# A change to a kernel

A Trainium2 kernel in raw Bass. Each change is traced through the code before it is run; then its result is given, and at the end why.

## The reference

~~~python
import numpy as np
import jax
import jax.numpy as jnp
def _softmax(x, axis=-1):
    return jax.nn.softmax(x, axis=axis)
def _gelu(x):
    return jax.nn.gelu(x, approximate=True)
def _silu(x):
    return jax.nn.silu(x)
def _sigmoid(x):
    return jax.nn.sigmoid(x)
def _layernorm(x, axis=-1, eps=1e-05):
    m = jnp.mean(x, axis=axis, keepdims=True)
    v = jnp.var(x, axis=axis, keepdims=True)
    return (x - m) / jnp.sqrt(v + eps)
def _scatter_add(tgt, idx, src, axis=0):
    return tgt.at[idx].add(src)
def _segment_sum(src, seg, n):
    return jax.ops.segment_sum(src, seg, n)
kernel_name = 'mk_cond_resid_d2_seqx_r2_4a87ed'
def setup_inputs(seed: int=0):
    np.random.seed(seed)
    _w = jnp.asarray
    def _rec_inputs():
        import jax
        import jax.numpy as jnp
        _rk = jax.random.key(seed)
        x = -0.000125 + 0.9999 * jax.random.normal(jax.random.fold_in(_rk, 1), (4, 1024, 512), jnp.float32)
        _lenS = 1024 - jax.random.randint(jax.random.fold_in(_rk, 7), (4,), 0, max(1, 1024 // 4) + 1, jnp.int32)
        _lenS2 = 1024 - jax.random.randint(jax.random.fold_in(_rk, 8), (4,), 0, max(1, 1024 // 4) + 1, jnp.int32)
        cond_1024 = 0.00513981 + 1.0024 * jax.random.normal(jax.random.fold_in(_rk, 11), (4, 512), jnp.float32)
        return (x, cond_1024)
    x, cond_1024 = _rec_inputs()
    def _L0_cond_setup():
        import jax, jax.numpy as jnp
        import numpy as np
        IN_FEATURES = 512
        OUT_FEATURES = 512
        BATCH = 32
        SEQ = 512
        EPS = 1e-08
        key = jax.random.key(seed)
        k1, k2, k3 = jax.random.split(key, 3)
        Efou = jax.random.normal(k1, (BATCH, SEQ, IN_FEATURES), dtype=jnp.float32)
        y = jax.random.normal(k2, (BATCH, IN_FEATURES), dtype=jnp.float32)
        weight = jax.random.normal(k3, (IN_FEATURES, OUT_FEATURES), dtype=jnp.float32)
        return {'Efou': Efou, 'y': y, 'weight': weight}
    _L0_cond_all = _L0_cond_setup()
    _L0_cond_in = {k: v for k, v in _L0_cond_all.items() if k in ('weight',)}
    del _L0_cond_all
    def _L1_cond_setup():
        import jax, jax.numpy as jnp
        import numpy as np
        D, HS, HE, E, K = (512, 1024, 512, 8, 2)
        B, T = (4, 512)
        N_SHARED = 1
        key = jax.random.key(seed)
        ks = jax.random.split(key, 9)
        g = lambda k, shape, s: jax.random.normal(k, shape, jnp.float32) * s
        return {'x': g(ks[0], (B, T, D), 1.0), 't_emb': g(ks[1], (B, D), 1.0), 'router_W': g(ks[2], (2 * D, E), 0.01), 'router_bias': jnp.zeros((E,), jnp.float32), 'w1': g(ks[3], (D, HS), 0.02), 'w3': g(ks[4], (D, HS), 0.02), 'w2': g(ks[5], (HS, D), 0.02), 'W1e': g(ks[6], (E, D, HE), 0.02), 'W2e': g(ks[7], (E, HE, D), 0.02)}
    _L1_cond_all = _L1_cond_setup()
    _L1_cond_in = {k: v for k, v in _L1_cond_all.items() if k in ('router_W', 'router_bias', 'w1', 'w3', 'w2', 'W1e', 'W2e')}
    del _L1_cond_all
    return {'x': x, 'cond_1024': cond_1024, 'L0_cond_weight': _L0_cond_in['weight'], 'L1_cond_router_W': _L1_cond_in['router_W'], 'L1_cond_router_bias': _L1_cond_in['router_bias'], 'L1_cond_w1': _L1_cond_in['w1'], 'L1_cond_w3': _L1_cond_in['w3'], 'L1_cond_w2': _L1_cond_in['w2'], 'L1_cond_W1e': _L1_cond_in['W1e'], 'L1_cond_W2e': _L1_cond_in['W2e']}
def reference(x, cond_1024, L0_cond_weight, L1_cond_router_W, L1_cond_router_bias, L1_cond_w1, L1_cond_w3, L1_cond_w2, L1_cond_W1e, L1_cond_W2e):
    import jax
    import jax.numpy as jnp
    def _L0_cond_ref(Efou, y, weight):
        import jax, jax.numpy as jnp
        import numpy as np
        IN_FEATURES = 512
        OUT_FEATURES = 512
        BATCH = 32
        SEQ = 512
        EPS = 1e-08
        scale = 1.0 / np.sqrt(np.float32(weight.shape[0]))
        ys = y * scale
        d = jax.lax.rsqrt(jnp.einsum('bi,io->bo', ys * ys, weight * weight) + EPS)
        out = jnp.einsum('bsi,io->bso', Efou * ys[:, None, :], weight) * d[:, None, :]
        return out
    def _L1_cond_ref(x, t_emb, router_W, router_bias, w1, w3, w2, W1e, W2e):
        import jax, jax.numpy as jnp
        import numpy as np
        D, HS, HE, E, K = (512, 1024, 512, 8, 2)
        B, T = (4, 512)
        N_SHARED = 1
        Bb, Tt, C = x.shape
        xf = x.reshape(-1, C)
        tf = jnp.broadcast_to(t_emb[:, None, :], (Bb, Tt, C)).reshape(-1, C)
        N = xf.shape[0]
        shared = jax.nn.silu(xf @ w1) * (xf @ w3) @ w2
        s = jax.nn.sigmoid((jnp.concatenate([xf, tf], axis=-1) @ router_W).astype(jnp.float32))
        sel_scores = s + router_bias
        _, topk_idx = jax.lax.top_k(sel_scores, K)
        s_sel = jnp.take_along_axis(s, topk_idx, axis=1)
        denom = s_sel.sum(axis=1, keepdims=True)
        gates = jnp.where(denom > 1e-09, s_sel / (denom + 1e-09), 1.0 / K).astype(x.dtype)
        combine = jnp.zeros((N, E), x.dtype).at[jnp.arange(N)[:, None], topk_idx].add(gates)
        h = jax.nn.gelu(jnp.einsum('nc,ech->enh', xf, W1e), approximate=False)
        y = jnp.einsum('enh,ehc->enc', h, W2e)
        routed = jnp.einsum('ne,enc->nc', combine, y)
        return ((shared + routed) / (N_SHARED + K)).reshape(Bb, Tt, C)
    x = x + _L0_cond_ref(x, cond_1024, L0_cond_weight)
    x = x + _L1_cond_ref(x, cond_1024, L1_cond_router_W, L1_cond_router_bias, L1_cond_w1, L1_cond_w3, L1_cond_w2, L1_cond_W1e, L1_cond_W2e)
    return x
_drawn_inputs = setup_inputs
def setup_inputs(seed=0):
    import zlib
    import numpy as np
    out = dict(_drawn_inputs(seed))
    spreads = {'L1_cond_router_bias': (0.0, 0.769)}
    factors = {'L1_cond_router_W': 19.985}
    for name, (base, spread) in spreads.items():
        noise = np.random.default_rng([zlib.crc32(name.encode()), seed]).standard_normal(out[name].shape)
        drawn = base * np.exp(spread * noise) if base else spread * noise
        out[name] = jnp.asarray(drawn.astype(out[name].dtype))
    for name, factor in factors.items():
        out[name] = (out[name] * factor).astype(out[name].dtype)
    return out
~~~

## The kernel

This version passes the check below. Parts that the changes do not touch are left out, as marked.

~~~python
import numpy as np
import concourse.bass as bass
from concourse import mybir
from concourse.alu_op_type import AluOpType as ALU
from contextlib import ExitStack
FP32 = mybir.dt.float32
FP32R = mybir.dt.float32r
INT32 = mybir.dt.int32
ACT = mybir.ActivationFunctionType
AX = mybir.AxisListType
P = 128
BATCH, SEQ, D = 4, 1024, 512
TOK = BATCH * SEQ
DC = D // P
HS = 1024
HC = HS // P
HE = 512
E = 8
K = 2
BLK = 512
NBLK = TOK // BLK
SUB = BLK // P
NT = TOK // P
RING = 4
TILES = K * TOK // P + E - 1
PAIR = 2
PADDED = -(-TILES // PAIR) * PAIR
SLOTS = PADDED * P
TURNS = TILES // RING
PADROWS = P
EPS = 1e-8
THIRD = 1.0 / 3.0
PIECE = 1024
HALF = DC * D
EP = E * 2 * HALF // PIECE
WRING = 4
HRING = 2 * WRING
KIB = 1024
C_ID, C_TRI, C_ONE, C_THR, C_REV, C_TIX, C_END = 0, 128, 256, 384, 416, 424, 424 + TILES
def piece_at(n, hc):
# ... lines 41 to 47 left out
def shared_moe_kernel(nc, xT, w0, condT, router_w, router_b, shared_w, expert_w, consts, tokid, padslots, padrows, out):
    ctx = ExitStack()
    with ctx:
        base = -(-nc.sbuf_base // 128) * 128
        def sb(name, shape, dt, kib):
            return nc.alloc_sbuf_tensor_at(name, [P] + shape, dt, offset=base + int(kib * KIB))
        def sem(name):
            return ctx.enter_context(nc.semaphore(name))
# ... lines 56 to 66 left out
        xh = sb("xh", [2, DC, BLK], FP32R, 128)
        xl = sb("xl", [2, DC, BLK], FP32R, 112)
        xg = sb("xg", [RING, D], FP32, 144)
        xgth = sb("xgth", [2, DC, P], FP32R, 152)
        xgtl = sb("xgtl", [2, DC, P], FP32R, 156)
        hid = sb("hid", [2, HE], FP32, 128)
        hidth = sb("hidth", [2, DC, P], FP32R, 132)
        hidtl = sb("hidtl", [2, DC, P], FP32R, 136)
        ys = sb("ys", [RING, D], FP32, 176)
        xs = sb("xs", [2, PAIR, D], FP32, 192)
        x1tok = sb("x1tok", [2, SUB, D], FP32, 160)
        w0sq = sb("w0sq", [DC, D], FP32, 160)
        xres = sb("xres", [SUB, D], FP32, 160)
        outst = sb("outst", [SUB, D], FP32, 168)
        idrw = sb("idrw", [DC, P + E], FP32, 176)
        condp = sb("condp", [DC, BATCH, E], FP32, 179)
        logp = sb("logp", [NT, DC, E], FP32, 180)
        gh = sb("gh", [2, BLK], FP32R, 176)
        gl = sb("gl", [2, BLK], FP32R, 180)
        w0s = sb("w0s", [DC, D], FP32, 184)
        sil = sb("sil", [2, BLK], FP32, 184)
        gm = sb("gm", [2, BLK], FP32, 188)
        wraw = sb("wraw", [2, 1024], FP32, 192)
        rt = sb("rt", [8, NT * E], FP32, 192)
        at = [200.0]
        def small(name, shape, dt=FP32):
            n = 1
            for s in shape:
                n *= s
            t = sb(name, shape, dt, at[0])
            at[0] += -(-n * 4 // 32) * 32 / KIB
            assert base + at[0] * KIB <= nc.sbuf_usable_end
            return t
        cst = small("cst", [C_END])
# ... lines 101 to 105 left out
        modsq = small("modsq", [DC, BATCH])
        dvar = small("dvar", [DC, BATCH])
        dtmp = small("dtmp", [DC, BATCH])
        dsc = small("dsc", [DC, BATCH])
        rconst = small("rconst", [BATCH, E])
        score = small("score", [NT, E])
        tid = small("tid", [NT], INT32)
        rec = small("rec", [K, NT, 2], INT32)
        sadr = small("sadr", [K, NT], INT32)
        slot = small("slot", [PADDED, 2], INT32)
        turn_of = small("turn_of", [TILES], INT32)
        place_of = small("place_of", [TILES], INT32)
        loads = small("loads", [3, E], INT32)
        o8 = small("o8", [8, E])
        e8 = small("e8", [6, E])
        s32 = small("s32", [8, NT])
        pairs = [ctx.enter_context(nc.psum_tensor(f"banks{2 * i}", [P, 2, 512], FP32)) for i in range(4)]
        bank = [pairs[i // 2][:, i % 2, :] for i in range(8)]
        lin_ps, tok_ps, misc_ps = bank[0:2], pairs[1:3], bank[6]
        a_ps, b_ps, o_ps = bank[0:2], bank[2:4], bank[4:8]
        rank_ps = bank[0]
        xt_ps, h_ps, ht_ps, y_ps = bank[0:2], bank[2:4], bank[4:6], bank[6:8]
        def chunks(s):
            return tok_ps[s % 2][:, :, 0:2 * (P + E)].rearrange("p b (c n) -> p b c n", c=2)
        x1t_d = nc.dram_tensor("x1t_d", [NBLK, P, DC, BLK], FP32)
        x1_d = nc.dram_tensor("x1_d", [TOK + PADROWS, D], FP32)
        xs_d = nc.dram_tensor("xs_d", [SLOTS, D], FP32)
        we_d = nc.dram_tensor("we_d", [EP, P, 2, PIECE], FP32R)
        slots_d = nc.dram_tensor("slots_d", [SLOTS, 2], INT32)
        small_in = sem("small_in")
        cond_in = sem("cond_in")
        w0_in = [sem(f"w0_in{k}") for k in range(2)]
        pads_in = sem("pads_in")
        xin_in = [sem(f"xin_in{j}") for j in range(2)]
        wraw_in = [sem(f"wraw_in{j}") for j in range(2)]
        xh_ready, xl_ready = sem("xh_ready"), sem("xl_ready")
        wmh_ready, wml_ready = sem("wmh_ready"), sem("wml_ready")
        prep = sem("prep")
# ... lines 144 to 151 left out
        w_high, w_split = sem("w_high"), sem("w_split")
        logit_done, score_done = sem("logit_done"), sem("score_done")
        ab_done, sil_done = sem("ab_done"), sem("sil_done")
        gm_done = sem("gm_done")
        gh_ready, gl_ready = sem("gh_ready"), sem("gl_ready")
        down_done, o_done = sem("down_done"), sem("o_done")
        xres_in, out_stored = sem("xres_in"), sem("out_stored")
        step = sem("step")
        mask_done, rank_mm, rank_done = sem("mask_done"), sem("rank_mm"), sem("rank_done")
        sadr_done, listed, slots_in, tables_done = sem("sadr_done"), sem("listed"), sem("slots_in"), sem("tables_done")
        er_in = [sem(f"er_in{j}") for j in range(2)]
        eh_ready, el_ready = sem("eh_ready"), sem("el_ready")
        ehl_out = [sem(f"ehl_out{j}") for j in range(2)]
        we_in = [sem(f"we_in{i}") for i in range(HRING)]
        weights_in = sem("weights_in")
        rows_in = [sem(f"rows_in{j}") for j in range(2)]
        staged = [sem(f"staged{j}") for j in range(2)]
        xg_in = [sem(f"xg_in{j}") for j in range(2)]
        tx_done, th_done, mm1_done, mm2_done = sem("tx_done"), sem("th_done"), sem("mm1_done"), sem("mm2_done")
        xgth_done, hidth_done = sem("xgth_done"), sem("hidth_done")
        xgt_done, hid_done, hidt_done = sem("xgt_done"), sem("hid_done"), sem("hidt_done")
        ys_done = sem("ys_done")
        added = sem("added")
        block = ctx.enter_context(nc.Block())
        @block.sync
        def _(sp):
# ... lines 178 to 183 left out
                sp.dma_start(w0s[:, :, k * D // 2:(k + 1) * D // 2], w0[:, :, k * D // 2:(k + 1) * D // 2]).then_inc(w0_in[k], 16)
            sp.dma_start(rw[:, :, :], router_w).then_inc(small_in, 16)
            sp.dma_start(xin[:, 0], xT[0]).then_inc(xin_in[0], 16)
            sp.dma_start(cst[:, :], consts).then_inc(small_in, 16)
            sp.dma_start(rb[:, :], router_b).then_inc(small_in, 16)
            sp.dma_start(tid[:, :], tokid).then_inc(small_in, 16)
            sp.dma_start(xin[:, 1], xT[1]).then_inc(xin_in[1], 16)
            for j in range(2):
                sp.dma_start(wraw[:, j, :], shared_w[j]).then_inc(wraw_in[j], 16)
            sp.dma_start(slots_d[:, :].rearrange("(p t) c -> p (t c)", p=P), padslots).then_inc(pads_in, 16)
            sp.dma_start(x1_d[TOK:TOK + PADROWS, :], padrows).then_inc(pads_in, 16)
            sp.dma_start(out[TOK:TOK + PADROWS, :], padrows).then_inc(pads_in, 16)
            for n in range(NBLK):
                j = n % 2
                sp.wait_ge(xh_ready, 4 * n + 4)
                sp.wait_ge(x1t_done, 4 * n + 4 + 2)
                if n < NBLK - 2:
                    sp.dma_start(xin[:, j], xT[n + 2]).then_inc(xin_in[j], 16)
                else:
                    sp.wait_ge(x1t_out[j], 16 + 16)
# ... lines 204 to 215 left out
            def load_res(n):
                sp.wait_ge(o_done, 4 * n)
                sp.dma_start(xres[:, :, :], x1_d[bass.ds(n * BLK, BLK), :].rearrange("(s p) d -> p s d", p=P)).then_inc(xres_in, 16)
            def store_out(n):
                sp.wait_ge(o_done, 4 * n + 4)
                sp.dma_start(out[bass.ds(n * BLK, BLK), :].rearrange("(s p) d -> p s d", p=P), outst[:, :, :]).then_inc(out_stored, 16)
            def load_x1t(n, j):
                sp.wait_ge(xh_ready, 4 * (NBLK + n + 1))
                sp.wait_ge(xl_ready, 4 * (NBLK + n + 1))
                sp.dma_start(xin[:, j], x1t_d[bass.ds(n + 2, 1)].rearrange("a p c t -> p (a c) t")).then_inc(xin_in[j], 16)
            def move_piece(n, hc):
                q, _, half, j = piece_at(n, hc)
                if q + 1 < EP:
                    sp.wait_ge(ehl_out[1 - j], 16 * half + 16)
                    sp.dma_start(eraw[:, 1 - j, 1], expert_w[q + 1]).then_inc(er_in[1 - j], 16)
                sp.wait_ge(el_ready, q + 1)
                sp.dma_start(we_d[q].rearrange("p s n -> p (s n)").bitcast(FP32), ehl[:, j].bitcast(FP32)).then_inc(ehl_out[j], 16)
# ... lines 233 to 242 left out
            def table(row_, r, most):
                return sp.value_load(loads[0:1, row_, r:r + 1], min_val=0, max_val=most)
            def load_weight(i, e, place):
                sp.dma_start(we[:, place, i % 2].rearrange("p a h s c n -> p (a h) (s c n)").bitcast(FP32),
                             we_d[bass.ds(e * 4 + i % 2 * 2, 2)].rearrange("h p s n -> p h (s n)").bitcast(FP32)).then_inc(we_in[i % HRING], 16)
            def weight_loaded(i):
                sp.wait_ge(we_in[i % HRING], 16 * (i // HRING) + 16)
                sp.sem_inc(weights_in, 1)
            sp.wait_ge(tables_done, 3)
            first = [table(0, r, E - 1) for r in range(WRING)]
            for j in range(2):
                sp.wait_ge(ehl_out[j], 16 * EP // 2 + 16)
            load_weight(0, first[0], slice(0, 1))
            for n in (NBLK - 2, NBLK - 1):
                store_out(n - 1)
                load_res(n)
            weight_loaded(0)
            sp.wait_ge(ab_done, HC * NBLK)
            load_weight(1, first[0], slice(0, 1))
            store_out(NBLK - 1)
            weight_loaded(1)
            for i in range(2, HRING):
                load_weight(i, first[i // 2], slice(i // 2, i // 2 + 1))
                weight_loaded(i)
            for r in range(WRING, E):
                e, place, over = table(0, r, E - 1), table(1, r, WRING - 1), table(2, r, TILES)
                sp.wait_ge(mm2_done, over + 1)
                for i in (2 * r, 2 * r + 1):
                    load_weight(i, e, bass.ds(place, 1))
                    weight_loaded(i)
            sp.wait_ge(pads_in, 48)
            sp.wait_ge(out_stored, 16 * NBLK)
            sp.wait_ge(added, 16 * TILES)
        @block.tensor
        def _(pe):
            pe.sem_inc(lin_done, 1)
            pe.sem_inc(tok_done, 5)
            pe.sem_inc(mm2_done, 1)
            for o in range(DC):
                if o % 2 == 0:
# ... lines 283 to 287 left out
            def condition_logits():
                pe.wait_ge(prep, 5)
                pe.wait_ge(small_in, 64)
                for c in range(DC):
                    last = pe.matmul(misc_ps[:, 16:16 + BATCH * E], ones, condp[:, c].rearrange("p b e -> p (b e)"),
                                     start=(c == 0), stop=(c == DC - 1))
                last.then_inc(misc_done, 1)
# ... lines 295 to 348 left out
            def shared_block(n, j):
                for hc in range(HC):
                    up(n, hc, j)
                    if hc:
                        down(n, hc - 1)
                    else:
                        down(n - 1, HC - 1)
# ... lines 356 to 364 left out
            for hc in range(HC):
                if hc == 5:
                    pe.wait_ge(mask_done, 1)
                    pe.wait_ge(gm_done, HC + 4 + 1 + 2)
                    pe.matmul(rank_ps[:, 0:NT * E], tri, rt[:, 4, :], start=True, stop=True)
                    pe.matmul(rank_ps[:, NT * E:2 * NT * E], ones, rt[:, 4, :], start=True, stop=True).then_inc(rank_mm, 1)
                if hc == 6:
                    pe.wait_ge(rank_done, 1)
# ... lines 373 to 377 left out
            with pe.Fori(1, NBLK // 2) as h:
                for j in range(2):
                    shared_block(2 * h + j, j)
            def transpose_x(t, k, turn):
                if k % PAIR == 0:
                    pe.wait_ge(xg_in[k // PAIR % 2], 16 * turn + 16)
                pe.wait_ge(xgt_done, t + 1)
                for c in range(DC):
                    last = pe.transpose(xt_ps[k % 2][:, c * P:(c + 1) * P], xg[:, k % RING, c * P:(c + 1) * P], ident)
                last.then_inc(tx_done, 1)
            def transpose_h(t, k):
                pe.wait_ge(hid_done, t + 1 + 2)
                pe.wait_ge(hidt_done, t + 1)
                for c in range(DC):
                    last = pe.transpose(ht_ps[k % 2][:, c * P:(c + 1) * P], hid[:, k % 2, c * P:(c + 1) * P], ident)
                last.then_inc(th_done, 1)
            def product(ps, high, low, place, m):
                for c in range(DC):
                    w_hi, w_lo = (we[:, bass.ds(place, 1), m, c // 2, part, c % 2, :].rearrange("p a n -> p (a n)") for part in range(2))
                    pe.matmul(ps, high[:, c, :], w_hi, start=(c == 0), stop=False)
                    pe.matmul(ps, high[:, c, :], w_lo, start=False, stop=False)
                    last = pe.matmul(ps, low[:, c, :], w_hi, start=False, stop=(c == DC - 1))
                return last
            def expert_of(t):
                return (pe.value_load(turn_of[0:1, bass.ds(t, 1)], min_val=0, max_val=E - 1),
                        pe.value_load(place_of[0:1, bass.ds(t, 1)], min_val=0, max_val=WRING - 1))
            def matmul1(t, k):
                turn, place = expert_of(t)
                pe.wait_ge(weights_in, 2 * turn + 1)
                pe.wait_ge(xgt_done, t + 1 + 2)
                pe.wait_ge(hid_done, t + 1)
                product(h_ps[k % 2][:, :], xgth[:, k % 2], xgtl[:, k % 2], place, 0).then_inc(mm1_done, 1)
            def matmul2(t, k):
                turn, place = expert_of(t)
                pe.wait_ge(weights_in, 2 * turn + 2)
                pe.wait_ge(hidt_done, t + 1 + 2)
                pe.wait_ge(ys_done, t + 1)
                product(y_ps[k % 2][:, :], hidth[:, k % 2], hidtl[:, k % 2], place, 1).then_inc(mm2_done, 1)
            pe.wait_ge(tables_done, 3)
            pe.wait_ge(gm_done, HC * NBLK - 1 + 2)
            transpose_x(0, 0, 0)
# ... lines 419 to 439 left out
        def _(act):
            act.sem_inc(x1_done, 2)
            act.sem_inc(hid_done, 2)
            def x_high(j, c):
                act.activation(xh[:, j, c, :], xin[:, j, c, :], ACT.Copy).then_inc(xh_ready, 1)
            def weight_high(b):
                if b > 1:
                    act.wait_ge(lin_done, 2 * DC * (b - 1) + 1)
                for c in range(DC):
                    act.activation(wmh[:, b % 2, c, :], w0s[:, c, :], ACT.Copy,
                                   scale=mod[:, c, b:b + 1]).then_inc(wmh_ready, 1)
            def by_token(n, turn, j):
                act.wait_ge(x1_out[j], 16 * turn + 16)
                for s in range(SUB):
                    act.wait_ge(tok_done, 4 * n + s + 1 + 5)
# ... lines 455 to 458 left out
                act.wait_ge(x1_done, SUB * n + SUB + 2)
                act.dma_start(x1_d[bass.ds(n * BLK, BLK), :].rearrange("(s p) d -> p s d", p=P), x1tok[:, j]).then_inc(x1_out[j], 16)
            for k in range(2):
                act.wait_ge(w0_in[k], 16)
# ... lines 463 to 481 left out
            def w2_high(g):
                act.wait_ge(wraw_in[g % 2], 16 * ((HC + g) // 2) + 16)
                act.wait_ge(lin_done, DC * NBLK + 1)
                act.activation(w2h[:, 2 * g:2 * g + 2, :].rearrange("p b n -> p (b n)"), wraw[:, g % 2, :],
                               ACT.Copy).then_inc(w_high, 1)
# ... lines 487 to 489 left out
            def gate(n, hc):
                act.wait_ge(ab_done, HC * n + hc + 1)
                act.activation(sil[:, hc % 2, :], a_ps[hc % 2][:, :], ACT.Silu).then_inc(sil_done, 1)
            def hidden_high(n, hc):
                act.wait_ge(gm_done, HC * n + hc + 1 + 2)
                act.activation(gh[:, hc % 2, :], gm[:, hc % 2, :], ACT.Copy).then_inc(gh_ready, 1)
            def next_high(n, hc, j, turn):
                if hc == 2:
                    act.wait_ge(xin_in[(j + 1) % 2], 16 * turn + 16)
                    act.wait_ge(ab_done, HC * n)
                if 2 <= hc < 2 + DC:
                    x_high((j + 1) % 2, hc - 2)
            def piece_high(n, hc):
                if piece_at(n, hc):
                    _, half, _, j = piece_at(n, hc)
                    act.wait_ge(er_in[j], 16 * half + 16)
                    act.activation(ehl[:, j, 0], eraw[:, j, 1], ACT.Copy).then_inc(eh_ready, 1)
            def block_steps(n, j, turn, pieces=True):
                for hc in range(HC):
                    gate(n, hc)
                    if turn is not None:
                        next_high(n, hc, j, turn)
                    hidden_high(n, hc)
                    if pieces:
                        piece_high(n, hc)
# ... lines 515 to 519 left out
                    w2_high(1 + hc // 2)
                piece_high(0, hc)
            block_steps(1, 1, NBLK // 2 + 1)
            with act.Fori(1, NBLK // 2 - 1) as h:
                block_steps(2 * h, 0, NBLK // 2 + h)
                block_steps(2 * h + 1, 1, NBLK // 2 + h + 1)
            block_steps(NBLK - 2, 0, NBLK - 1, False)
            def load_rows(t, k, turn):
                j = k // PAIR % 2
                act.wait_ge(staged[j], 16 * turn + 16)
                act.dma_start(xg[:, k % RING:k % RING + PAIR, :],
                              xs_d[bass.ds(t * P, PAIR * P), :].rearrange("(t p) d -> p t d", p=P)).then_inc(xg_in[j], 16)
            act.wait_ge(xl_ready, DC * 2 * NBLK)
            load_rows(0, 0, 0)
            load_rows(PAIR, PAIR, 0)
            block_steps(NBLK - 1, 1, None, False)
            def take_x(t, k):
                act.wait_ge(tx_done, t + 1)
                act.activation(xgth[:, k % 2].rearrange("p c n -> p (c n)"), xt_ps[k % 2][:, :], ACT.Copy).then_inc(xgth_done, 1)
            def experts_step(t, k, turn, more=True, rows=True):
                act.wait_ge(mm1_done, t + 1)
                act.activation(hid[:, k % 2, :], h_ps[k % 2][:, :], ACT.Gelu).then_inc(hid_done, 1)
                if more:
# ... lines 543 to 554 left out
        def _(dve):
            steps = [0]
            def then(ins):
                steps[0] += 1
                ins.then_inc(step, 1)
                dve.wait_ge(step, steps[0])
# ... lines 561 to 565 left out
            dve.wait_ge(cond_in, 16)
            dve.tensor_scalar(mod[:, :, :], cnd[:, :, :], float(np.float32(1.0) / np.sqrt(np.float32(D))), None, ALU.mult).then_inc(prep, 1)
            dve.wait_ge(prep, 1)
            dve.tensor_tensor(modsq[:, :, :], mod[:, :, :], mod[:, :, :], ALU.mult).then_inc(prep, 1)
            for k in range(2):
                half = slice(k * D // 2, (k + 1) * D // 2)
                dve.wait_ge(w0_in[k], 16)
                dve.tensor_tensor(w0sq[:, :, half], w0s[:, :, half], w0s[:, :, half], ALU.mult).then_inc(prep, 1)
            def x_low(m, j, c):
                dve.wait_ge(xh_ready, DC * m + c + 1)
                dve.tensor_tensor(xl[:, j, c, :], xin[:, j, c, :], xh[:, j, c, :].bitcast(FP32), ALU.subtract).then_inc(xl_ready, 1)
            def weight_low(b, c):
                dve.wait_ge(wmh_ready, DC * b + c + 1)
                dve.scalar_tensor_tensor(wml[:, b % 2, c, :], w0s[:, c, :], mod[:, c, b:b + 1],
                                         wmh[:, b % 2, c, :].bitcast(FP32), ALU.mult, ALU.subtract).then_inc(wml_ready, 1)
            for c in range(DC):
                weight_low(0, c)
# ... lines 583 to 585 left out
            dve.tensor_tensor(condp[:, :, :, :], cnd[:, :, :].unsqueeze(3).to_broadcast([P, DC, BATCH, E]),
                              rw[:, DC:2 * DC, :].unsqueeze(2).to_broadcast([P, DC, BATCH, E]), ALU.mult).then_inc(prep, 1)
            dve.wait_ge(misc_done, 1)
            dve.tensor_scalar(dvar[:, :, :].rearrange("p c b -> p (c b)"), misc_ps[:, 0:DC * BATCH], EPS, None,
# ... lines 590 to 598 left out
            for n in range(NBLK):
                j = n % 2
                for o in range(DC):
# ... lines 602 to 606 left out
                    dve.scalar_tensor_tensor(x1t[:, j, o, :], lin_ps[o % 2][:, :], dsc[:, o, n // 2:n // 2 + 1],
                                             xin[:, j, o, :], ALU.mult, ALU.add).then_inc(x1t_done, 1)
                    if j == 0 and n + 2 < NBLK:
                        weight_low(n // 2 + 1, o)
# ... lines 611 to 613 left out
                w_hi = w13h[:, n].rearrange("p m c n -> p (m c n)").bitcast(FP32)
                dve.tensor_tensor(w13l[:, n].rearrange("p m c n -> p (m c n)"), wraw[:, j, :], w_hi, ALU.subtract).then_inc(w_split, 1)
            def w2_low(g):
                dve.wait_ge(w_high, HC + g + 1)
                dve.tensor_tensor(w2l[:, 2 * g:2 * g + 2, :].rearrange("p b n -> p (b n)"), wraw[:, g % 2, :],
                                  w2h[:, 2 * g:2 * g + 2, :].rearrange("p b n -> p (b n)").bitcast(FP32),
                                  ALU.subtract).then_inc(w_split, 1)
            w2_low(0)
            dve.wait_ge(misc_done, 2)
# ... lines 623 to 626 left out
            dve.tensor_tensor(score[:, :, :].rearrange("p (b t) e -> p b t e", b=BATCH),
                              score[:, :, :].rearrange("p (b t) e -> p b t e", b=BATCH),
                              rconst[:, :, :].unsqueeze(2).to_broadcast([P, BATCH, NT // BATCH, E]), ALU.add).then_inc(logit_done, 1)
            def product(n, hc):
                dve.wait_ge(sil_done, HC * n + hc + 1)
                dve.tensor_tensor(gm[:, hc % 2, :], sil[:, hc % 2, :], b_ps[hc % 2][:, :], ALU.mult).then_inc(gm_done, 1)
            def hidden_low(n, hc):
                dve.wait_ge(gh_ready, HC * n + hc + 1)
                dve.tensor_tensor(gl[:, hc % 2, :], gm[:, hc % 2, :], gh[:, hc % 2, :].bitcast(FP32), ALU.subtract).then_inc(gl_ready, 1)
            def output(n):
                dve.wait_ge(down_done, HC * (n + 1))
                dve.wait_ge(xres_in, 16 * (n + 1))
                dve.wait_ge(out_stored, 16 * n)
                for s in range(SUB):
                    dve.scalar_tensor_tensor(outst[:, s, :], o_ps[s][:, :], THIRD, xres[:, s, :], ALU.mult, ALU.add).then_inc(o_done, 1)
            def block_step(n, hc, j, more):
                product(n, hc)
                if more and 2 <= hc < 2 + DC:
                    x_low(NBLK + n + 1, (j + 1) % 2, hc - 2)
                hidden_low(n, hc)
            def row(r, shape=(NT, E), dt=None):
                v = rt[:, r, :] if dt is None else rt[:, r, :].bitcast(dt)
                return v.rearrange("p (a b) -> p a b", b=shape[1])
            def per_tile(v):
                return v.unsqueeze(2).to_broadcast([P, NT, E])
            def per_expert(v):
                return v.unsqueeze(1).to_broadcast([P, NT, E])
            SEL, KEY, CHOICE, MASK = 0, 1, (2, 3), 4
# ... lines 655 to 677 left out
            WITHIN, TOTAL, PING, PONG, POS = 0, 1, 5, 6, 7
            def scan_tiles():
                src = TOTAL
                for d, dst in ((1, PING), (2, PONG), (4, PING), (8, PONG), (16, PING)):
                    dve.tensor_copy(row(dst)[:, 0:d, :], row(src)[:, 0:d, :])
                    then(dve.tensor_tensor(row(dst)[:, d:NT, :], row(src)[:, d:NT, :], row(src)[:, 0:NT - d, :], ALU.add))
                    src = dst
            def first_slots():
                count = row(PING)[:, NT - 1, :]
                then(dve.tensor_tensor(row(PONG, (E, NT)), count.unsqueeze(2).to_broadcast([P, E, NT]),
                                       cst[:, C_THR:C_THR + NT].unsqueeze(1).to_broadcast([P, E, NT]), ALU.is_gt))
                then(dve.tensor_reduce(e8[:, 0, :], row(PONG, (E, NT)), AX.X, ALU.add))
                src = 0
                for d, dst in ((1, 1), (2, 2), (4, 1)):
                    dve.tensor_copy(e8[:, dst, 0:d], e8[:, src, 0:d])
                    then(dve.tensor_tensor(e8[:, dst, d:E], e8[:, src, d:E], e8[:, src, 0:E - d], ALU.add))
                    src = dst
                then(dve.tensor_tensor(e8[:, 3, :], e8[:, 1, :], e8[:, 0, :], ALU.subtract))
                then(dve.tensor_scalar(e8[:, 4, :], e8[:, 3, :], float(P), None, ALU.mult))
                then(dve.tensor_tensor(row(POS), row(PING), row(TOTAL), ALU.subtract))
                then(dve.tensor_tensor(row(POS), row(POS), row(WITHIN), ALU.add))
                then(dve.tensor_tensor(row(POS), row(POS), per_expert(e8[:, 4, :]), ALU.add))
            def slot_rows():
                for k in range(K):
                    pos = s32[:, 3, :].bitcast(INT32)
                    tile_, part = s32[:, 4, :].bitcast(INT32), s32[:, 5, :].bitcast(INT32)
                    then(dve.tensor_tensor(row(PONG), row(CHOICE[k]), row(POS), ALU.mult))
                    then(dve.tensor_reduce(s32[:, 0, :], row(PONG), AX.X, ALU.add))
                    then(dve.tensor_copy(pos, s32[:, 0, :]))
                    then(dve.tensor_single_scalar(tile_, pos, 7, ALU.logical_shift_right))
                    then(dve.tensor_single_scalar(part, pos, P - 1, ALU.bitwise_and))
                    dve.scalar_tensor_tensor(sadr[:, k, :], part, float(PADDED), tile_, ALU.mult, ALU.add).then_inc(sadr_done, 1)
            def turns():
                some, upto, place, last, turn = (o8[:, r, :] for r in (0, 1, 2, 3, 4))
                index = cst[:, C_TIX:C_TIX + E]
                then(dve.tensor_scalar(some, e8[:, 0, :], 0.5, None, ALU.is_gt))
                src = 0
                for d, dst in ((1, 2), (2, 3), (4, 1)):
                    dve.tensor_copy(o8[:, dst, 0:d], o8[:, src, 0:d])
                    then(dve.tensor_tensor(o8[:, dst, d:E], o8[:, src, d:E], o8[:, src, 0:E - d], ALU.add))
                    src = dst
                used = o8[:, 1, E - 1:E]
                then(dve.tensor_tensor(turn, index, upto, ALU.subtract))
                then(dve.tensor_scalar(turn, turn, used, None, ALU.add))
                then(dve.scalar_tensor_tensor(last, upto, -1.0, turn, ALU.add, ALU.subtract))
                then(dve.tensor_tensor(last, last, some, ALU.mult))
                then(dve.tensor_tensor(turn, turn, last, ALU.add))
                then(dve.tensor_scalar(last, index, used, None, ALU.min))
                then(dve.tensor_scalar(place, last, float(WRING), float(-WRING), ALU.is_ge, ALU.mult))
                then(dve.tensor_tensor(place, place, last, ALU.add))
                dve.tensor_copy(loads[:, 1, :], place)
                match = rt[:, PING, 0:E * E].rearrange("p (a b) -> p a b", b=E)
                def pick(row_, wanted, values):
                    then(dve.tensor_tensor(match, turn.unsqueeze(1).to_broadcast([P, E, E]),
                                           wanted.unsqueeze(2).to_broadcast([P, E, E]), ALU.is_equal))
                    then(dve.tensor_tensor(match, match, values.unsqueeze(1).to_broadcast([P, E, E]), ALU.mult))
                    then(dve.tensor_reduce(o8[:, 5, :], match, AX.X, ALU.add))
                    return dve.tensor_copy(loads[:, row_, :], o8[:, 5, :])
                then(pick(0, last, index))
                then(dve.tensor_scalar(last, last, float(-WRING), None, ALU.add))
                pick(2, last, e8[:, 1, :]).then_inc(tables_done, 1)
            def tile_tables():
                then(dve.tensor_scalar(o8[:, 7, :], o8[:, 0, :], -2.0 * TILES, 2.0 * TILES, ALU.mult, ALU.add))
                then(dve.tensor_tensor(o8[:, 7, :], o8[:, 7, :], e8[:, 1, :], ALU.add))
                then(dve.tensor_scalar(o8[:, 6, :], o8[:, 1, :], -1.0, None, ALU.add))
                cmp_ = rt[0:1, PING:PING + 3, :].rearrange("p a b -> p (a b)")[:, 0:TILES * E].rearrange("p (t e) -> p t e", e=E)
                then(dve.tensor_tensor(cmp_, o8[0:1, 7, :].unsqueeze(1).to_broadcast([1, TILES, E]),
                                       cst[0:1, C_TIX:C_TIX + TILES].unsqueeze(2).to_broadcast([1, TILES, E]), ALU.is_le))
                turn, place = rt[0:1, WITHIN, 0:TILES], rt[0:1, TOTAL, 0:TILES]
                then(dve.tensor_reduce(turn, cmp_, AX.X, ALU.add))
                then(dve.tensor_scalar(turn, turn, o8[0:1, 6, E - 1:E], None, ALU.min))
                dve.tensor_copy(turn_of[0:1, :], turn).then_inc(tables_done, 1)
                then(dve.tensor_scalar(place, turn, float(WRING), float(-WRING), ALU.is_ge, ALU.mult))
                dve.tensor_tensor(place_of[0:1, :], place, turn, ALU.add).then_inc(tables_done, 1)
            def piece_low(n, hc):
                if piece_at(n, hc):
                    q, _, _, j = piece_at(n, hc)
                    dve.wait_ge(eh_ready, q + 1)
                    dve.tensor_tensor(ehl[:, j, 1], eraw[:, j, 1], ehl[:, j, 0].bitcast(FP32), ALU.subtract).then_inc(el_ready, 1)
            for hc in range(HC):
                block_step(0, hc, 0, True)
# ... lines 759 to 768 left out
            for hc in range(HC):
# ... lines 770 to 772 left out
                if hc == 1:
                    dve.tensor_tensor(row(MASK), row(CHOICE[0]), row(CHOICE[1]), ALU.add).then_inc(mask_done, 1)
                    gates()
                if hc == 4:
                    dve.wait_ge(rank_mm, 1)
                    then(dve.tensor_copy(rt[:, WITHIN:TOTAL + 1, :].rearrange("p a b -> p (a b)"), rank_ps[:, :]))
                    dve.sem_inc(rank_done, 1)
                    scan_tiles()
                if hc == 5:
                    first_slots()
                if hc == 6:
                    slot_rows()
                if hc == 7:
                    turns()
                    tile_tables()
                piece_low(1, hc)
            with dve.Fori(1, NBLK // 2 - 1) as h:
                for j in range(2):
                    for hc in range(HC):
                        block_step(2 * h + j, hc, j, True)
                        if hc == 0:
                            output(2 * h + j - 1)
# ... lines 795 to 800 left out
            def take_x(t, k):
                dve.wait_ge(xgth_done, t + 1)
                dve.tensor_tensor(xgtl[:, k % 2].rearrange("p c n -> p (c n)"), xt_ps[k % 2][:, :],
                                  xgth[:, k % 2].rearrange("p c n -> p (c n)").bitcast(FP32), ALU.subtract).then_inc(xgt_done, 1)
            def take_h(t, k):
                dve.wait_ge(hidth_done, t + 1)
                dve.tensor_tensor(hidtl[:, k % 2].rearrange("p c n -> p (c n)"), ht_ps[k % 2][:, :],
                                  hidth[:, k % 2].rearrange("p c n -> p (c n)").bitcast(FP32), ALU.subtract).then_inc(hidt_done, 1)
            def take_y(t, k, reused=True):
                dve.wait_ge(mm2_done, t + 1 + 1)
                if reused:
                    dve.wait_ge(added, 16 * (t + 1 - RING))
                dve.tensor_scalar(ys[:, k % RING, :], y_ps[k % 2][:, :], slot[:, bass.ds(t, 1), 1].bitcast(FP32), None,
                                  ALU.mult).then_inc(ys_done, 1)
            take_x(0, 0)
            output(NBLK - 1)
            dve.wait_ge(slots_in, 16)
            take_x(1, 1)
            take_h(0, 0)
# ... lines 820 to 829 left out
            for t in range(RING * TURNS + 1, TILES):
                if t + 1 < TILES:
                    take_x(t + 1, t + 1)
                take_y(t - 1, t - 1)
                take_h(t, t)
            take_y(TILES - 1, TILES - 1)
        @block.gpsimd
        def _(pool):
            IO = bass.IndirectOffsetOnAxis
            pool.wait_ge(pads_in, 48)
            for k in range(K):
                pool.wait_ge(sadr_done, k + 1)
                for i in range(NT):
                    pool.indirect_dma_start(slots_d[:, :], IO(sadr[:, k, i:i + 1], 0), rec[:, k, i, :], None).then_inc(listed, 16)
            pool.wait_ge(listed, 16 * K * NT)
            pool.dma_start(slot[:, :, :], slots_d[:, :].rearrange("(p t) c -> p t c", p=P)).then_inc(slots_in, 16)
            pool.wait_ge(slots_in, 16)
            pool.wait_ge(tables_done, 3)
            for j in range(2):
                pool.wait_ge(x1_out[j], 16 * NBLK // 2 + 16)
            def store_rows(g):
                pool.wait_ge(rows_in[g % 2], 16 * PAIR * (g // 2 + 1))
                pool.dma_start(xs_d[g * PAIR * P:(g + 1) * PAIR * P, :].rearrange("(t p) d -> p t d", p=P),
                               xs[:, g % 2]).then_inc(staged[g % 2], 16)
            for g in range(PADDED // PAIR):
                if g >= 2:
                    pool.wait_ge(staged[g % 2], 16 * (g // 2))
                for k in range(PAIR):
                    t = g * PAIR + k
                    pool.indirect_dma_start(xs[:, g % 2, k, :], None, x1_d[:, :], IO(slot[:, t, 0:1], 0)).then_inc(rows_in[g % 2], 16)
                if g:
                    store_rows(g - 1)
            store_rows(PADDED // PAIR - 1)
            def scatter(t):
                pool.wait_ge(ys_done, t + 1 + 2)
                if t:
                    pool.wait_ge(added, 16 * t)
                pool.indirect_dma_start(out[:, :], IO(slot[:, t, 0:1], 0), ys[:, t % RING, :], None,
                                        compute_op=ALU.add).then_inc(added, 16)
            pool.wait_ge(out_stored, 16 * NBLK)
            for t in range(TILES):
                scatter(t)
def _by_partition(a, chunks):
    a = a.reshape(*a.shape[:-2], chunks, P, a.shape[-1])
    return np.ascontiguousarray(np.swapaxes(a, -3, -2))
# ... lines 875 to 886 left out
def kernel(**inputs):
# ... lines 888 to 910 left out
    args = {n: nc.dram_tensor(n, v.shape, mybir.dt.from_np(v.dtype), kind="ExternalInput").ap() for n, v in arrays.items()}
    out = nc.dram_tensor("out", (TOK + PADROWS, D), FP32, kind="ExternalOutput").ap()
# ... lines 913 to 916 left out
~~~

## The check

Each version is built for the chip and then run in the instruction-level simulator with its race detector on. The run must end, and the outputs must be finite and agree with the reference within bounds. A version can fail by a data race, a semaphore race, a deadlock, NaN or inf, wrong values, a read of memory that it has not written, or a refusal by the build. The simulator fills memory that was never written with NaN and refuses most reads of bytes that still belong to an earlier tile. The race detector takes semaphore waits and drains, with what follows from them, as order. Queue order serves between TensorE's matmuls and transposes, except in the row-tile case below; on another engine it does not order a compute instruction's write after an earlier compute instruction's read, whatever the distance. It also counts as data races, when nothing orders them, two engines on one PSUM bank and 32-partition quadrant, reads included; two matmuls from different row tiles of one tiling mode into one bank and quadrant; and two Pool instructions in which different Q7 cores both read or both write the same 16 partitions, the cores being counted from each operand's start partition. A wait on an engine's compute instruction covers its earlier compute instructions. Most reads of SBUF or PSUM bytes last written under another tensor's name are refused, padding included.

## Change 1, to the kernel above

~~~diff
--- before.py
+++ after.py
@@ -28,6 +28,8 @@
 SLOTS = PADDED * P
 TURNS = TILES // RING
 PADROWS = P
+ROW = D + 2
+XB = 4
 EPS = 1e-8
 THIRD = 1.0 / 3.0
 PIECE = 1024
@@ -73,7 +75,7 @@
         hidth = sb("hidth", [2, DC, P], FP32R, 132)
         hidtl = sb("hidtl", [2, DC, P], FP32R, 136)
         ys = sb("ys", [RING, D], FP32, 176)
-        xs = sb("xs", [2, PAIR, D], FP32, 192)
+        xrow = sb("xrow", [XB, ROW], FP32, 192)
         x1tok = sb("x1tok", [2, SUB, D], FP32, 160)
         w0sq = sb("w0sq", [DC, D], FP32, 160)
         xres = sb("xres", [SUB, D], FP32, 160)
@@ -88,7 +90,7 @@
         gm = sb("gm", [2, BLK], FP32, 188)
         wraw = sb("wraw", [2, 1024], FP32, 192)
         rt = sb("rt", [8, NT * E], FP32, 192)
-        at = [200.0]
+        at = [200.125]
         def small(name, shape, dt=FP32):
             n = 1
             for s in shape:
@@ -128,10 +130,10 @@
         def chunks(s):
             return tok_ps[s % 2][:, :, 0:2 * (P + E)].rearrange("p b (c n) -> p b c n", c=2)
         x1t_d = nc.dram_tensor("x1t_d", [NBLK, P, DC, BLK], FP32)
-        x1_d = nc.dram_tensor("x1_d", [TOK + PADROWS, D], FP32)
-        xs_d = nc.dram_tensor("xs_d", [SLOTS, D], FP32)
+        x1_d = nc.dram_tensor("x1_d", [TOK, D], FP32)
+        xs_d = nc.dram_tensor("xs_d", [SLOTS, ROW], FP32)
         we_d = nc.dram_tensor("we_d", [EP, P, 2, PIECE], FP32R)
-        slots_d = nc.dram_tensor("slots_d", [SLOTS, 2], INT32)
+        xs_rec = xs_d[:, D:ROW].rearrange("(t p) c -> p t c", p=P).bitcast(INT32)
         small_in = sem("small_in")
         cond_in = sem("cond_in")
         w0_in = [sem(f"w0_in{k}") for k in range(2)]
@@ -158,14 +160,15 @@
         xres_in, out_stored = sem("xres_in"), sem("out_stored")
         step = sem("step")
         mask_done, rank_mm, rank_done = sem("mask_done"), sem("rank_mm"), sem("rank_done")
-        sadr_done, listed, slots_in, tables_done = sem("sadr_done"), sem("listed"), sem("slots_in"), sem("tables_done")
+        sadr_done, slots_in, tables_done = sem("sadr_done"), sem("slots_in"), sem("tables_done")
         er_in = [sem(f"er_in{j}") for j in range(2)]
         eh_ready, el_ready = sem("eh_ready"), sem("el_ready")
         ehl_out = [sem(f"ehl_out{j}") for j in range(2)]
         we_in = [sem(f"we_in{i}") for i in range(HRING)]
         weights_in = sem("weights_in")
-        rows_in = [sem(f"rows_in{j}") for j in range(2)]
-        staged = [sem(f"staged{j}") for j in range(2)]
+        xrow_in = [sem(f"xrow_in{b}") for b in range(XB)]
+        xrow_out = [sem(f"xrow_out{b}") for b in range(XB)]
+        rec_put = sem("rec_put")
         xg_in = [sem(f"xg_in{j}") for j in range(2)]
         tx_done, th_done, mm1_done, mm2_done = sem("tx_done"), sem("th_done"), sem("mm1_done"), sem("mm2_done")
         xgth_done, hidth_done = sem("xgth_done"), sem("hidth_done")
@@ -190,8 +193,7 @@
             sp.dma_start(xin[:, 1], xT[1]).then_inc(xin_in[1], 16)
             for j in range(2):
                 sp.dma_start(wraw[:, j, :], shared_w[j]).then_inc(wraw_in[j], 16)
-            sp.dma_start(slots_d[:, :].rearrange("(p t) c -> p (t c)", p=P), padslots).then_inc(pads_in, 16)
-            sp.dma_start(x1_d[TOK:TOK + PADROWS, :], padrows).then_inc(pads_in, 16)
+            sp.dma_start(xs_rec, padslots.rearrange("p (t c) -> p t c", c=2)).then_inc(pads_in, 16)
             sp.dma_start(out[TOK:TOK + PADROWS, :], padrows).then_inc(pads_in, 16)
             for n in range(NBLK):
                 j = n % 2
@@ -249,6 +251,9 @@
                 sp.wait_ge(we_in[i % HRING], 16 * (i // HRING) + 16)
                 sp.sem_inc(weights_in, 1)
             sp.wait_ge(tables_done, 3)
+            for b in range(XB):
+                sp.wait_ge(xrow_out[b], 16 * (K * NT // XB))
+            sp.dma_start(slot[:, :, :], xs_rec).then_inc(slots_in, 16)
             first = [table(0, r, E - 1) for r in range(WRING)]
             for j in range(2):
                 sp.wait_ge(ehl_out[j], 16 * EP // 2 + 16)
@@ -270,7 +275,7 @@
                 for i in (2 * r, 2 * r + 1):
                     load_weight(i, e, bass.ds(place, 1))
                     weight_loaded(i)
-            sp.wait_ge(pads_in, 48)
+            sp.wait_ge(pads_in, 32)
             sp.wait_ge(out_stored, 16 * NBLK)
             sp.wait_ge(added, 16 * TILES)
         @block.tensor
@@ -526,10 +531,11 @@
             block_steps(NBLK - 2, 0, NBLK - 1, False)
             def load_rows(t, k, turn):
                 j = k // PAIR % 2
-                act.wait_ge(staged[j], 16 * turn + 16)
                 act.dma_start(xg[:, k % RING:k % RING + PAIR, :],
-                              xs_d[bass.ds(t * P, PAIR * P), :].rearrange("(t p) d -> p t d", p=P)).then_inc(xg_in[j], 16)
+                              xs_d[bass.ds(t * P, PAIR * P), 0:D].rearrange("(t p) d -> p t d", p=P)).then_inc(xg_in[j], 16)
             act.wait_ge(xl_ready, DC * 2 * NBLK)
+            for b in range(XB):
+                act.wait_ge(xrow_out[b], 16 * (K * NT // XB))
             load_rows(0, 0, 0)
             load_rows(PAIR, PAIR, 0)
             block_steps(NBLK - 1, 1, None, False)
@@ -699,14 +705,10 @@
                 then(dve.tensor_tensor(row(POS), row(POS), per_expert(e8[:, 4, :]), ALU.add))
             def slot_rows():
                 for k in range(K):
-                    pos = s32[:, 3, :].bitcast(INT32)
-                    tile_, part = s32[:, 4, :].bitcast(INT32), s32[:, 5, :].bitcast(INT32)
                     then(dve.tensor_tensor(row(PONG), row(CHOICE[k]), row(POS), ALU.mult))
                     then(dve.tensor_reduce(s32[:, 0, :], row(PONG), AX.X, ALU.add))
-                    then(dve.tensor_copy(pos, s32[:, 0, :]))
-                    then(dve.tensor_single_scalar(tile_, pos, 7, ALU.logical_shift_right))
-                    then(dve.tensor_single_scalar(part, pos, P - 1, ALU.bitwise_and))
-                    dve.scalar_tensor_tensor(sadr[:, k, :], part, float(PADDED), tile_, ALU.mult, ALU.add).then_inc(sadr_done, 1)
+                    then(dve.tensor_copy(sadr[:, k, :], s32[:, 0, :]))
+                    dve.sem_inc(sadr_done, 1)
             def turns():
                 some, upto, place, last, turn = (o8[:, r, :] for r in (0, 1, 2, 3, 4))
                 index = cst[:, C_TIX:C_TIX + E]
@@ -836,30 +838,27 @@
         @block.gpsimd
         def _(pool):
             IO = bass.IndirectOffsetOnAxis
-            pool.wait_ge(pads_in, 48)
-            for k in range(K):
-                pool.wait_ge(sadr_done, k + 1)
-                for i in range(NT):
-                    pool.indirect_dma_start(slots_d[:, :], IO(sadr[:, k, i:i + 1], 0), rec[:, k, i, :], None).then_inc(listed, 16)
-            pool.wait_ge(listed, 16 * K * NT)
-            pool.dma_start(slot[:, :, :], slots_d[:, :].rearrange("(p t) c -> p t c", p=P)).then_inc(slots_in, 16)
-            pool.wait_ge(slots_in, 16)
-            pool.wait_ge(tables_done, 3)
+            def load_row(q):
+                pool.dma_start(xrow[:, q % XB, 0:D], x1_d[q % NT * P:(q % NT + 1) * P, :]).then_inc(xrow_in[q % XB], 16)
+            def put_row(q):
+                k, i, b = q // NT, q % NT, q % XB
+                pool.wait_ge(xrow_in[b], 16 * (q // XB) + 16)
+                pool.tensor_copy(xrow[:, b, D:ROW].bitcast(INT32), rec[:, k, i, :]).then_inc(rec_put, 1)
+                pool.wait_ge(rec_put, q + 1)
+                pool.indirect_dma_start(xs_d[:, :], IO(sadr[:, k, i:i + 1], 0), xrow[:, b, :], None).then_inc(xrow_out[b], 16)
             for j in range(2):
                 pool.wait_ge(x1_out[j], 16 * NBLK // 2 + 16)
-            def store_rows(g):
-                pool.wait_ge(rows_in[g % 2], 16 * PAIR * (g // 2 + 1))
-                pool.dma_start(xs_d[g * PAIR * P:(g + 1) * PAIR * P, :].rearrange("(t p) d -> p t d", p=P),
-                               xs[:, g % 2]).then_inc(staged[g % 2], 16)
-            for g in range(PADDED // PAIR):
-                if g >= 2:
-                    pool.wait_ge(staged[g % 2], 16 * (g // 2))
-                for k in range(PAIR):
-                    t = g * PAIR + k
-                    pool.indirect_dma_start(xs[:, g % 2, k, :], None, x1_d[:, :], IO(slot[:, t, 0:1], 0)).then_inc(rows_in[g % 2], 16)
-                if g:
-                    store_rows(g - 1)
-            store_rows(PADDED // PAIR - 1)
+            pool.wait_ge(tables_done, 3)
+            pool.wait_ge(sadr_done, K)
+            pool.wait_ge(pads_in, 32)
+            for q in range(XB):
+                load_row(q)
+            for q in range(K * NT):
+                put_row(q)
+                if 1 <= q and q - 1 + XB < K * NT:
+                    pool.wait_ge(xrow_out[(q - 1) % XB], 16 * ((q - 1) // XB) + 16)
+                    load_row(q - 1 + XB)
+            pool.wait_ge(slots_in, 16)
             def scatter(t):
                 pool.wait_ge(ys_done, t + 1 + 2)
                 if t:
~~~

### Trace

1. Hunks in order.
- Constants: ROW = 514, XB = 4.
- `xs` becomes `xrow` [4, 514] at 192 KiB; `small` starts at 200.125.
- `x1_d` loses its 128 pad rows; `xs_d` becomes [SLOTS, 514]; `slots_d` goes; `xs_rec` views columns 512 to 513 of `xs_d`.
- Semaphores `listed`, `rows_in`, `staged` go; `xrow_in`, `xrow_out`, `rec_put` come.
- SP: pad records go to `xs_rec`, the pad rows of `x1_d` are no longer filled, `pads_in` totals 32, and SP loads `slot`.
- ACT: `load_rows` reads `xs_d[..., 0:D]` after four `xrow_out` waits.
- DVE: `sadr` is the plain position.
- Pool: gather and store become load row, append record, scatter to `xs_d`.

2. Space. `xrow` takes 4*514*4 = 8224 bytes from 192 KiB; `small` begins 8320 bytes after it, so they do not meet. The printed small tensors come to about 7.0 KB: `cst` 1984, `score` and `s32` 1024 each, `slot` 576, `rec` 512, and the rest. Some are left out, so the exact total cannot be formed; growth is 128 bytes. No sign of an overrun.

3. Does `xrow` race with `rt`, which starts at the same address? Pool waits `tables_done >= 3` before its first load. The third increment is on the `place_of` tensor_tensor, the last printed DVE reader of `rt`, and a wait on it covers earlier DVE work. TensorE's read of `rt[:, 4]` ends in `rank_mm`, on which DVE waited before. `wraw` readers precede the writes of `rt`. `rec` comes from `gates`, left out, called before `turns`. Closed by the `tables_done` wait.

4. The ring. Loads q = 0..3 fill buffers 0..3. put_row(0) waits `xrow_in[0] >= 16`, copies the record, waits `rec_put >= 1`, scatters. put_row(1) follows, then `xrow_out[0] >= 16` and load_row(4) into buffer 0. Middle trip q = 33: wait `xrow_out[0] >= 16*8+16 = 144`, nine scatters on buffer 0 (0, 4, ..., 32); load_row(36) goes to buffer 0. Last: at q = 61, 60+4 = 64 is not below 64, so loading stopped at q = 60 with row 63. Each buffer scatters 16 times, 256 in all, matching `16 * (K * NT // XB)`. One DMA is in flight per semaphore, so no wait can be met by a mixture.

5. The record copy on Pool is SBUF to SBUF, int32 both sides, two elements: legal. Could an fp32 path damage it? Token numbers lie below 2^24 and stay exact; gate bits near 2^30 would at worst lose low bits, about 4e-6 relative. The scatter waits for `rec_put`, so its source is complete and written under the name `xrow`.

6. Addresses. Position pos goes to `xs_d` row pos; `xs_rec` uses "(t p)", so slot[p, t] is row t*128+p. Consistent with `load_rows`. The pad records land before the scatters by `pads_in >= 32`. `sadr_done` reaches 2 by increments that follow a completed copy. Indices are distinct tokens' slots.

7. Deadlock? SP waits on `xrow_out` after `tables_done`; Pool needs `x1_out`, tables and pads, all issued earlier by ACT, DVE and SP. ACT's wait likewise needs only Pool. SP then loads `slot`, and Pool and DVE wait `slots_in`. No cycle.

8. Who writes columns 0 to 511 of every `xs_d` row that `load_rows` reads? TILES = 64+7 = 71, PADDED = 72, SLOTS = 9216. Scatters write K*TOK = 8192 rows. The SP pad DMA touches only columns 512 and 513. So at least 1024 rows have data columns that no printed line writes. Earlier, every slot was gathered from `x1_d`, pad slots from the zero rows `x1_d[TOK:]`, and stored whole.

9. Are such rows read? Expert counts are rounded up to 128, with remaining tiles at the end, and the 71 tiles are all computed. Together they hold 9088 rows against 8192 written, so at least 896 unwritten rows are loaded into `xg` on any routing. `xs_d` is an internal DRAM tensor, so those values are NaN. `transpose_x` carries them to `xt_ps`, `take_x` to `xgth`, the subtraction to `xgtl`, then the product and Gelu to `hid`. The Trainium skill describes a TensorE transpose as a pass with identity.

10. Does the zero pad gate remove it? `ys = y * slot[...,1]` is NaN times 0, which is NaN. The scatter adds it to `out[TOK:...]`. Even if `kernel`, partly left out, drops those rows, NaN has passed through engine instructions. No printed line clears it.

11. Ranking. The ring, the aliasing, the counts and the waits close. The certain fault is the unwritten data part of pad slots, met at a `load_rows` that takes in a partly filled tile and carried on by `transpose_x`. It is a never-written read by cause, and here, in `xs_d`, an internal DRAM tensor read as FP32, it shows as NaN, since the fill is NaN. The forecast is NaN on the way, with a refusal of the read as the second possibility, and a small chance that NaN confined to discarded rows is tolerated.

Verdict before the run: it produces NaN or inf (chance of passing: 13 in 100).

### Result

The version produced NaN or inf.

~~~text
NonfiniteError: xs_d has 20480 nan elements, 15.625%
~~~

## Trying a fix

Steps 8 and 9 found it. The message's percentage implies 131072 elements, `PAIR * P * D` of one `load_rows`; 20480 NaN elements are 40 unwritten rows of `xs_d`. The data columns need finite contents before the scatters. Pad positions depend on routing, so every slot tile takes `padrows`.

~~~diff
--- before.py
+++ after.py
@@ -194,4 +194,6 @@
             for j in range(2):
                 sp.dma_start(wraw[:, j, :], shared_w[j]).then_inc(wraw_in[j], 16)
+            for t in range(PADDED):
+                sp.dma_start(xs_d[t * P:(t + 1) * P, 0:D], padrows).then_inc(pads_in, 16)
             sp.dma_start(xs_rec, padslots.rearrange("p (t c) -> p t c", c=2)).then_inc(pads_in, 16)
             sp.dma_start(out[TOK:TOK + PADROWS, :], padrows).then_inc(pads_in, 16)
@@ -276,5 +278,5 @@
                     load_weight(i, e, bass.ds(place, 1))
                     weight_loaded(i)
-            sp.wait_ge(pads_in, 32)
+            sp.wait_ge(pads_in, 16 * (PADDED + 2))
             sp.wait_ge(out_stored, 16 * NBLK)
             sp.wait_ge(added, 16 * TILES)
@@ -851,5 +853,5 @@
             pool.wait_ge(tables_done, 3)
             pool.wait_ge(sadr_done, K)
-            pool.wait_ge(pads_in, 32)
+            pool.wait_ge(pads_in, 16 * (PADDED + 2))
             for q in range(XB):
                 load_row(q)
~~~

The 72 fills cover columns 0 to 511 of all 9216 rows, and Pool waits for 16 * 74 = 1184 before its first scatter, so real rows overwrite the fill and pad rows keep it. The fills and the record DMA touch disjoint columns. The risks are the many outstanding DMAs on SP, a detector that treats interleaved columns as overlapping, and a second fault that the NaN hid. No on-chip space is added, so a pass is likely. Chance of passing: 86 in 100.

The patched version passed the check.

The pass confirms that finite data columns in all 9216 rows remove the NaN, and that no second fault hid behind it in this check; the patched version was not run on a chip. The patch cures the fault: every row that `load_rows` reads is now written. It keeps the ring and the scatter, but the data columns of 8192 rows are written twice. That `padrows` holds finite values rested on left-out lines. The three hunks were tested only together.

## Why change 1 failed

The rule that decides the case comes from the check: memory that was never written holds NaN. A padded buffer that is loaded by whole tiles must therefore have every row of those tiles written before the load, in every column that the load takes.

Before the change this held without a separate fill of `xs_d`: Pool gathered a row of `x1_d` for every slot, pads likely from the rows that `padrows` filled, and `store_rows` stored all of `xs[:, g % 2]` for each pair of tiles.

On a chip the unwritten rows would hold leftover bytes. A zero gate and discarded rows would hide finite ones, though the contents of `padslots` and most of `kernel` are not printed. A leftover NaN would not be hidden by a zero gate. The failing version was not run on a chip.

The trace in hindsight. The forecast was right. Step 8 decided it with "The SP pad DMA touches only columns 512 and 513", and step 9 showed that such rows are read; both hold. Step 10's zero gate and its target `out[TOK:...]`, and step 8's "zero rows", rest on array contents that are left out; the result did not need them. The message names `xs_d`, so the later spread through `transpose_x` and Gelu is not shown by the run. The result settles step 11's doubt between NaN and a refused read. The patched version keeps the ring and the record copy of steps 4 and 5, and it passed.

To carry over. When a gather that fills every slot of a padded DRAM buffer becomes a scatter of real rows only, count rows and columns written against those the later loads read, and find who writes the data part of the pad slots.
